# A change to a kernel

A Trainium2 kernel in raw Bass. Each change is traced through the code before it is run; then its result is given, and at the end why.

## The inputs

From the reference program:

~~~python
kernel_name = 'mk_early_fusion_d2_tok_img256_r4_3bea68'
~~~

The reference program's inputs, by name, type and shape:

~~~text
x: float32 [8, 3, 128, 128]
txt: float32 [8, 128, 64]
L0_tok_Wp: float32 [768, 64]
L0_tok_bp: float32 [64]
L0_tok_W1: float32 [2, 64]
L0_tok_b1: float32 [64]
L0_tok_W2: float32 [64, 64]
L0_tok_b2: float32 [64]
L0_attn_W_alpha: float32 [64, 64]
L0_attn_W_beta: float32 [64, 64]
L0_attn_W_unary: float32 [64, 64]
L0_attn_b_unary: float32 [64]
L0_attn_W_r: float32 [64, 64]
L0_ffn_ln1_w: float32 [64]
L0_ffn_ln2_w: float32 [64]
L0_ffn_wq: float32 [64, 64]
L0_ffn_wk: float32 [32, 64]
L0_ffn_wv: float32 [32, 64]
L0_ffn_wo: float32 [64, 64]
L0_ffn_router_w: float32 [8, 64]
L0_ffn_w1: float32 [8, 170, 64]
L0_ffn_w2: float32 [8, 64, 170]
L0_ffn_w3: float32 [8, 170, 64]
L1_attn_Wt: float32 [64, 32]
L1_attn_Wx: float32 [32, 64]
L1_attn_bh: float32 [32]
L1_attn_Wa: float32 [32, 1]
L1_attn_ba: float32 [1]
L1_ffn_Wr: float32 [64, 8]
L1_ffn_br: float32 [8]
L1_ffn_W1: float32 [8, 64, 128]
L1_ffn_b1: float32 [8, 128]
L1_ffn_W2: float32 [8, 128, 64]
L1_ffn_b2: float32 [8, 64]
L1_ffn_gamma: float32 [64]
L1_ffn_beta: float32 [64]
~~~

## The kernel

This version passes the check below. Parts that the changes do not touch are left out, as marked.

~~~python
from contextlib import ExitStack
import numpy as np
import concourse.bass as bass
from concourse import mybir
ALU = mybir.AluOpType
ACT = mybir.ActivationFunctionType
F32 = mybir.dt.float32
BF16 = mybir.dt.bfloat16
X = mybir.AxisListType.X
B = 8
CH, HW, PS = 3, 128, 16
NPS = HW // PS
NPATCH = NPS * NPS
TXT = 128
N = NPATCH + TXT
D = 64
P = N // 2
NT = 2 * B
TOK = B * N
KC = CH * PS * PS // 128
PAIRS = B // 2
CW = 2 * N
NH, NKV, HD = 4, 2, 16
NE, HID = 8, 170
HALL = NE * HID
MT = -(-HALL // 128)
MPAD = MT * 128
U = 32
IB = 128 // U
NCH = P // IB
RND = 8
FE = 128
CAP = float(-(-TOK * 5 // (4 * 8)))
NEG = -1e30
EARLY = 6
QK = (5, 0)
FILLS = 13
RSQ = {}
_at = 0
for _name, _n in (("z1", PAIRS), ("z2", PAIRS), ("xn", PAIRS), ("xr", 1), ("z3", PAIRS), ("z4", PAIRS), ("y", PAIRS)):
    RSQ[_name] = _at
    _at += _n
W64 = {}
_at = 0
for _name, _n in (("Wa", D), ("Wb", D), ("Wu", D + 1), ("WrT", D), ("ln1", 1), ("ln2", 1),
                  ("q", 128), ("k", 128), ("ks", 128), ("v", NKV * HD),
                  ("rw", NE), ("w1", HALL), ("w3", HALL),
                  ("wt", U), ("wx", 3 * U), ("e1", NE * FE), ("wr", NE)):
    W64[_name] = (_at, _n)
    _at += _n
NW64 = _at
C128 = {}
_at = 0
for _name, _n in (("ident", 128), ("qtab", N), ("cos", N), ("sin", N), ("head", NH), ("rank", NE), ("wo", D),
                  ("w2", MT * D), ("was", RND * U), ("ba", 1), ("bh", 1), ("gamma", D), ("beta", D),
                  ("e2", NE * D)):
# ... lines 57 to 59 left out
def early_fusion(nc, patches, wpatch, txt, w64_d, e1row, tok66, tok3, c128_d, b2_d, idb_d, sel_d, rep_d, mask_d, hot_d, out):
    qrows = nc.dram_tensor("qrows", (2, B, 3, P, U), BF16, kind="Internal").ap()
    with ExitStack() as ctx:
        def sb(name, shape, dt=F32):
            return ctx.enter_context(nc.sbuf_tensor(name, shape, dt))
        S = {n: ctx.enter_context(nc.semaphore(n)) for n in (
            "ld_x0", "ld_x1", "ld_txt", "ld_w64", "ld_row", "ld_c", "ld_tok", "ld_b", "ld_b2", "ld_hot", "st_q", "ld_q0", "ld_q", "st_out",
            "filled", "gc_ready", "gt_ready", "lnw_ready", "rep_ready",
            "dve", "ctr", "var", "veps", "rstd", "fo",
            "hid_mm", "hid", "emb_mm", "emb", "embT", "h0",
            "gmm",
            "z1", "zT_mm", "zT", "gv_mm", "v_sb", "zv_mm", "zv", "p_mm", "p_sb", "lo_mm", "hz1", "h1",
            "xn", "rr", "z2", "xT_mm", "xT", "v_mm", "vall", "qk_mm", "rope_cs", "keys", "headq", "vb", "s_mm", "nmax", "p_exp", "pnorm",
            "pt_mm", "pt_sb0", "pt_sb1", "y_mm", "y_sb0", "y_sb1", "pr_mm", "x2",
            "xr", "rT_mm", "rT", "lg_mm", "lg_max", "lg_exp", "wp3", "wT_mm", "wT", "up0_mm", "up_mm", "silu", "bw", "hh",
            "dn_mm", "ym", "ymT_mm", "h2",
            "z3", "aT_mm", "aT", "q_mm", "k_mm", "qp", "kb", "kp", "bld_mm", "tanh", "al_mm", "al_sb", "amax", "aexp", "pn",
            "pt2_mm", "pt2", "c_mm", "h3",
            "z4", "fT_mm", "fT", "msum", "rl_mm", "rl_max", "rl_exp", "ld_mm", "r2max", "r2exp", "e2exp",
            "wd", "zb", "hb", "wdT_mm", "wdT", "b2w_mm", "dg", "wB_mm", "bB_mm", "wbc", "w2s", "e1_mm", "gelu", "e2_mm", "oT",
            "o_mm", "y_out")}
        w64 = sb("w64", [128, NW64])
        c128 = sb("c128", [128, NC128])
        xP = sb("xP", [128, KC, B * NPATCH])
# ... lines 84 to 91 left out
        GT = sb("GT", [D, D])
        GC = sb("GC", [128, 2 * D])
        def w(name, lo=0, hi=None):
            at, n = W64[name]
            return w64[:, at + lo:at + (n if hi is None else hi)]
        def c(name):
            at, n = C128[name]
            return c128[:, at:at + n]
        ident = c("ident")
        H = sb("H", [P, NT, D])
        Z = sb("Z", [P, NT, D])
        Y = sb("Y", [P, NT, D])
        XN = sb("XN", [P, NT, D])
        HZ = sb("HZ", [P, NT, D])
        V = XN
        stat = sb("stat", [P, NT, 6])
        mv = sb("mv", [P, NT, 2])
        rstd = sb("rstd", [P, NT])
        mhalf = sb("mhalf", [P, NT])
        r2 = sb("r2", [P, NT])
        dg = sb("dg", [P, NT])
        TA = sb("TA", [128, TOK])
        TB = sb("TB", [128, TOK])
        embS = sb("embS", [D, B * NPATCH])
        ZV = sb("ZV", [D, B * D])
        PB = sb("PB", [128, B, D])
# ... lines 118 to 120 left out
        SP_ = sb("SP_", [128, 2, 2, NH, 3 * P])
# ... lines 122 to 125 left out
        PT = SP_[0:P, 1]
# ... lines 127 to 132 left out
        wp3 = sb("wp3", [P, NT, 3, NE], BF16)
        wT = sb("wT", [3 * NE, TOK], BF16)
        up_sb = sb("up_sb", [128, 3, 2, CW])
        silu, bw, hh = up_sb[:, 0], up_sb[:, 1], up_sb[:, 2]
        BW0 = SP_[:, :, :, :, :].rearrange("p a b c d -> p (a b c d)")[:, 0:MT * CW].rearrange("p (m n) -> p m n", m=MT)
        ym = sb("ym", [128, N])
        QA = up_sb[:, :, :, :].rearrange("p a b n -> p (a b n)")[:, 0:TOK]
        kcs = up_sb[:, 2, :, :]
        qp = sb("qp", [P, 2, B, 3, U], BF16)
        qr = sb("qr", [P, NT, U])
        kb = xP[0:3 * U, 0:3, :].rearrange("p k n -> p (k n)")
        khi = xP[0:3 * U, 3:5, :].rearrange("p k n -> p (k n)").bitcast(BF16)[:, 0:TOK]
        RH = sb("RH", [3 * U + 6, B, 2, N], BF16)
        LQ_ = sb("LQ_", [128, B, NCH, 128], BF16)
        LQ = LQ_[0:3 * U + 6]
        TH = SP_[:, :, :, :, :].rearrange("p a b c d -> p (a b c d)")[:, 0:12 * CW].rearrange("p (s j n) -> p s j n", s=4, j=3)
        AL = headq[:, 0, :].rearrange("p (a n) -> p a n", a=2)
# ... lines 150 to 164 left out
        ps = ctx.enter_context(nc.psum_tensor("ps", [128, 8, 512], F32))
        def bank(i, rows, *dims):
            n = 1
            for x in dims:
                n *= x
            v = ps[0:rows, i, 0:n]
            if len(dims) == 2:
                v = v.rearrange("p (a b) -> p a b", a=dims[0])
            if len(dims) == 3:
                v = v.rearrange("p (a b c) -> p a b c", a=dims[0], b=dims[1])
            return v
        def mm(out_, lhsT, rhs, start=True, stop=True, **k):
            return nc.tensor.matmul(out_, lhsT, rhs, start=start, stop=stop, **k)
        def bc(ap, n):
            return ap.unsqueeze(2).to_broadcast([ap.shape[0], ap.shape[1], n])
        def after(eng, name, n):
            if not isinstance(n, int) or n > 0:
                eng.wait_ge(S[name], n)
        block = ctx.enter_context(nc.Block())
        @block.sync
        def _(sp):
            for k in range(KC):
                sp.dma_start(xP[:, k, :], patches[:, k, :]).then_inc(S["ld_x0" if k < KC // 2 else "ld_x1"], 16)
            sp.dma_start(c128[:, :], c128_d).then_inc(S["ld_c"], 16)
            sp.wait_ge(S["qp"], 1)
            for half in range(2):
                sp.dma_start(qrows[half].rearrange("b a p u -> p (b a) u"),
                             qp[:, half, :, :, :].rearrange("p b a u -> p (b a) u")).then_inc(S["st_q"], 16)
            sp.wait_ge(S["st_q"], 32)
            for b in range(B):
                for half in range(2):
                    row = 3 * U + 3 * half
                    sp.dma_start(LQ[row:row + 3, b, :, :].rearrange("o c q -> o (c q)"),
                                 qrows[half, b].rearrange("a p u -> a (p u)")).then_inc(S["ld_q" if b else "ld_q0"], 16)
            for g in range(PAIRS):
                sp.wait_ge(S["y_out"], g + 1)
                for i in range(2):
                    sp.dma_start(out[2 * g:2 * g + 2, i * P:(i + 1) * P, :].rearrange("b p d -> p b d"),
                                 Y[:, 4 * g + i:4 * g + 4:2, :]).then_inc(S["st_out"], 16)
            sp.wait_ge(S["st_out"], 32 * PAIRS)
        @block.gpsimd
        def _(pool):
            pool.dma_start(idb[:, :], idb_d).then_inc(S["ld_b"], 16)
            pool.dma_start(rep[:, :], rep_d).then_inc(S["ld_b"], 16)
            pool.dma_start(sel[:, :], sel_d).then_inc(S["ld_b"], 16)
            pool.dma_start(mask[:, :], mask_d).then_inc(S["ld_b"], 16)
            pool.dma_start(RH[3 * U:3 * U + 6, :, :, :], hot_d).then_inc(S["ld_hot"], 16)
            fills = [(w64[D:128, :], 0.0), (GC[D:128, :], 0.0), (PB[D:128, :, :], 0.0), (TB[D:128, :], 0.0),
                     (ms[D:128, :], 0.0), (TA[D:128, :], 0.0),
                     (TA[D:D + 1, :], 1.0), (TB[D:D + 1, :], 1.0), (ms[D:D + 1, :], 1.0), (hid[D:D + 2, :], 1.0),
                     (ones[:, :], 1.0), (mhalf[:, :], -0.5), (Vall[:, :, :, :], 0.0)]
            for n, (ap, value) in enumerate(fills):
                if n:
                    pool.wait_ge(S["filled"], n)
                nc.gpsimd.memset(ap, value).then_inc(S["filled"], 1)
            pool.wait_ge(S["filled"], FILLS)
            pool.dma_start(w64[D:D + 1, W64["e1"][0]:NW64], e1row).then_inc(S["ld_row"], 16)
            def rsqrt(n, out_, in_, eps):
                pool.wait_ge(S["var"], n)
                nc.gpsimd.tensor_scalar(out_, in_, eps, None, ALU.add).then_inc(S["veps"], 1)
                pool.wait_ge(S["veps"], n)
                half = mhalf[:, 0:out_.shape[1]]
                nc.gpsimd.tensor_tensor(out_, out_, half, ALU.pow).then_inc(S["rstd"], 1)
            def layer_rstd(name, c):
                rsqrt(RSQ[name] + c + 1, rstd[:, 4 * c:4 * c + 4], mv[:, 4 * c:4 * c + 4, 1], 1e-5)
            for g in range(PAIRS):
                layer_rstd("z1", g)
            pool.wait_ge(S["z1"], PAIRS)
            nc.gpsimd.tensor_tensor(HZ[:, :, :], H[:, :, :], Z[:, :, :], ALU.add).then_inc(S["hz1"], 1)
            for g in range(PAIRS):
                layer_rstd("z2", g)
            for g in range(PAIRS):
                rsqrt(RSQ["xn"] + g + 1, r2[:, 4 * g:4 * g + 4], r2[:, 4 * g:4 * g + 4], 1e-6)
            for g in range(PAIRS):
                pool.wait_ge(S["rope_cs"], g + 1)
                nc.gpsimd.tensor_tensor(TB[:, g * CW:(g + 1) * CW], kcs[:, 0, :], kcs[:, 1, :], ALU.add
                                        ).then_inc(S["keys"], 1)
            def head_queries(g):
                after(pool, "s_mm", g * 2)
                nc.gpsimd.tensor_tensor(headq[:, :, :], QA[:, bass.ds(g * CW, CW)].unsqueeze(1).to_broadcast([128, NH, CW]),
                                        bc(c("head"), CW), ALU.mult).then_inc(S["headq"], 1)
            def values(g):
                after(pool, "y_mm", g * 2)
                nc.gpsimd.tensor_copy(Vb[:, :, :, :].rearrange("p t k e -> p (t k e)"),
                                      Vall[:, bass.ds(g * 4, 4), :, :].rearrange("p t k e -> p (t k e)")
                                      ).then_inc(S["vb"], 1)
            pool.wait_ge(S["keys"], PAIRS)
            head_queries(0)
            pool.wait_ge(S["vall"], 1)
            values(0)
            with pool.Fori(1, PAIRS) as g:
                head_queries(g)
                values(g)
            rsqrt(RSQ["xr"] + 1, r2[:, :], r2[:, :], 1e-6)
            for name in ("z3", "z4", "y"):
                for g in range(PAIRS):
                    layer_rstd(name, g)
        @block.scalar
        def _(act):
            act.dma_start(wpT[:, :, :], wpatch).then_inc(S["ld_tok"], 16)
            act.dma_start(t66[:, :], tok66).then_inc(S["ld_tok"], 16)
            act.dma_start(t3[:, :], tok3).then_inc(S["ld_tok"], 16)
            act.dma_start(w64[0:D, :], w64_d).then_inc(S["ld_w64"], 16)
            act.dma_start(H[NPATCH:P, 0:NT:2, :], txt[:, 0:P - NPATCH, :].rearrange("b p d -> p b d")
                          ).then_inc(S["ld_txt"], 16)
            act.dma_start(H[:, 1:NT:2, :], txt[:, P - NPATCH:TXT, :].rearrange("b p d -> p b d")
                          ).then_inc(S["ld_txt"], 16)
            act.dma_start(b2s[:, :], b2_d).then_inc(S["ld_b2"], 16)
            act.wait_ge(S["hid_mm"], 1)
            nc.scalar.activation(hid[0:D, :], bank(0, D, NPATCH), ACT.Relu).then_inc(S["hid"], 1)
            act.wait_ge(S["gmm"], 1)
            act.wait_ge(S["filled"], FILLS)
            nc.scalar.copy(GC[0:D, 0:D], bank(1, D, D))
            nc.scalar.copy(GC[0:D + 1, D:2 * D], bank(2, D + 1, D))
            nc.scalar.copy(GT[:, :], bank(3, D, D)).then_inc(S["gc_ready"], 1)
            act.wait_ge(S["emb_mm"], 1)
            nc.scalar.copy(embS[:, :], bank(4, D, B * NPATCH)).then_inc(S["emb"], 1)
            def feature_major(dst, done, ready):
                for g in range(PAIRS):
                    act.wait_ge(done, g + 1)
                    nc.scalar.copy(dst[0:D, g * CW:(g + 1) * CW], bank(g, D, CW)).then_inc(ready, 1)
            feature_major(TA, S["zT_mm"], S["zT"])
            for q in range(PAIRS):
                act.wait_ge(S["gv_mm"], q + 1)
                nc.scalar.copy(V[:, 4 * q:4 * q + 4, :], bank(4 + q, P, 4, 2 * D)[:, :, D:2 * D]).then_inc(S["v_sb"], 1)
            act.wait_ge(S["zv_mm"], 1)
            nc.scalar.copy(ZV[:, :], bank(0, D, B * D)).then_inc(S["zv"], 1)
            act.wait_ge(S["p_mm"], 1)
            nc.scalar.copy(PB[0:D, :, :], bank(1, D, B, D)).then_inc(S["p_sb"], 1)
            feature_major(TB, S["xT_mm"], S["xT"])
            act.wait_ge(S["v_mm"], 1)
            nc.scalar.copy(Vall[:, :, :, 0:HD].rearrange("p t k e -> p (t k) e"), bank(4, P, NT * NKV, HD)).then_inc(S["vall"], 1)
            act.wait_ge(S["vall"], 1)
            def exps(g):
                for i in range(2):
                    act.wait_ge(S["nmax"], g * 2 + (i + 1))
                    for h in range(NH):
                        nc.scalar.activation(Pex[:, i, h, 0:P], ps[0:P, 4 * i + h, 0:P], ACT.Exp,
                                             bias=nmx[:, i, 0, h:h + 1], scale=HD ** -0.5, accum_out=asum[:, i, 0, h:h + 1])
                        last = nc.scalar.activation(Pex[:, i, h, P:3 * P], ps[0:P, 4 * i + h, P:3 * P], ACT.Exp,
                                                    bias=nmx[:, i, 1, h:h + 1], scale=HD ** -0.5,
                                                    accum_out=asum[:, i, 1, h:h + 1])
                    last.then_inc(S["p_exp"], 1)
                act.wait_ge(S["pt_mm"], g * 2 + 2)
                nc.scalar.copy(PT[:, 1, :, :], ps[0:P, 4:8, 0:3 * P]).then_inc(S["pt_sb1"], 1)
                act.wait_ge(S["y_mm"], g * 2 + 2)
                nc.scalar.copy(yT[:, N:2 * N], ps[:, 4, 0:N]).then_inc(S["y_sb1"], 1)
            exps(0)
            with act.Fori(1, PAIRS) as g:
                exps(g)
            feature_major(TA, S["rT_mm"], S["rT"])
            act.wait_ge(S["lg_max"], 1)
            nc.scalar.activation(pr[:, :, :], lg[:, :, :], ACT.Exp).then_inc(S["lg_exp"], 1)
            def silu_of(g, m):
                rows = min(128, HALL - 128 * m)
                after(act, "bw", g * MT + max(m - 1, 0))
                nc.scalar.activation(silu[0:rows, m % 2, :], ps[0:rows, 3 * (m % 2), 0:CW],
                                     ACT.Silu).then_inc(S["silu"], 1)
            for m in range(MT):
                if m == EARLY:
                    act.wait_ge(S["wT_mm"], 1)
                    nc.scalar.copy(wT[:, :].rearrange("p (a b) -> p a b", a=2),
                                   ps[0:3 * NE, 5:7, :].bitcast(BF16)[:, :, 0:TOK // 2]).then_inc(S["wT"], 1)
                act.wait_ge(S["up0_mm"], m + 1)
                silu_of(0, m)
            def silus(g):
                for m in range(MT):
                    act.wait_ge(S["up_mm"], g * MT + (m + 1))
                    silu_of(g, m)
                    if m == 1:
                        out_ready(g - 1)
            def out_ready(g):
                act.wait_ge(S["dn_mm"], g * MT + MT)
                nc.scalar.copy(ym[:, :], bank(6, 128, N)).then_inc(S["ym"], 1)
            with act.Fori(1, PAIRS) as g:
                silus(g)
# ... lines 341 to 346 left out
            def softmax_exp(b):
                act.wait_ge(S["amax"], b + 1)
                for k in range(2):
                    last = nc.scalar.activation(AL[:, k, :], AL[:, k, :], ACT.Exp, bias=ast[:, k, 1:2],
                                                accum_out=ast[:, k, 2:3])
                last.then_inc(S["aexp"], 1)
            def tanhs(b):
                for r in range(RND):
                    act.wait_ge(S["bld_mm"], b * RND + (r + 1))
                    after(act, "al_mm", b * RND // 2 + r // 2 - 1)
                    nc.scalar.activation(TH[:, r % 4, :, :], ps[:, 3 * (r % 2):3 * (r % 2) + 3, 0:CW],
                                         ACT.Tanh).then_inc(S["tanh"], 1)
                    if r == 3 and b > 0:
                        softmax_exp(b - 1)
# ... lines 361 to 365 left out
            def gelus(g, experts=range(NE)):
                for e in experts:
                    act.wait_ge(S["e1_mm"], g * NE + (e + 1))
                    nc.scalar.activation(G1[:, g, e, :], ps[:, e % 4, 0:CW], ACT.Gelu).then_inc(S["gelu"], 1)
# ... lines 370 to 392 left out
        def _(dve):
            count = [0]
            def link(ins, base=0, beside=None):
                count[0] += 1
                ins.then_inc(S["dve"], 1)
                if beside is not None:
                    unweighted(beside)
                dve.wait_ge(S["dve"], base + count[0])
            V_ = nc.vector
            def stats(src, name, g):
                for t in range(4 * g, 4 * g + 4):
                    last = V_.bn_stats(stat[:, t, :], src[:, t, :])
                link(last)
                for t in range(4 * g, 4 * g + 4):
                    last = V_.bn_aggr(mv[:, t, :], stat[:, t, :])
                last.then_inc(S["var"], 1)
            def centre(src, dst, name, g):
                dve.wait_ge(S["var"], RSQ[name] + g + 1)
                t = slice(4 * g, 4 * g + 4)
                V_.tensor_tensor(dst[:, t, :], src[:, t, :], bc(mv[:, t, 0], D), ALU.subtract).then_inc(S["ctr"], 1)
            def scaled(dst, name, g):
                dve.wait_ge(S["rstd"], RSQ[name] + g + 1)
                dve.wait_ge(S["ctr"], CTR[name] + g + 1)
                t = slice(4 * g, 4 * g + 4)
                return V_.tensor_tensor(dst[:, t, :], dst[:, t, :], bc(rstd[:, t], D), ALU.mult)
            CTR = {name: k * PAIRS for k, name in enumerate(("z1", "z2", "z3", "z4", "y"))}
            def norm(src, dst, name, done, chunks=range(PAIRS)):
                ready = []
                for g in chunks:
                    stats(src, name, g)
                    centre(src, dst, name, g)
                    if ready:
                        scaled(dst, name, ready[-1]).then_inc(S[done], 1)
                    ready.append(g)
                scaled(dst, name, ready[-1]).then_inc(S[done], 1)
            dve.wait_ge(S["ld_w64"], 16)
            q0, v1 = W64["q"][0], W64["v"][0] + W64["v"][1]
            r0, w31 = W64["rw"][0], W64["w3"][0] + W64["w3"][1]
            V_.tensor_scalar(w64[0:D, q0:v1], w64[0:D, q0:v1], w("ln1")[0:D], None, ALU.mult)
            V_.tensor_scalar(w64[0:D, r0:w31], w64[0:D, r0:w31], w("ln2")[0:D], None, ALU.mult).then_inc(S["lnw_ready"], 1)
            dve.wait_ge(S["ld_b"], 64)
            V_.tensor_copy(LQ[0:3 * U, :, :, :].rearrange("p b c q -> p (b c) q"),
                           rep[:, :].unsqueeze(1).to_broadcast([3 * U, B * NCH, 128])).then_inc(S["rep_ready"], 1)
            dve.wait_ge(S["embT"], 1)
            V_.tensor_copy(H[0:NPATCH, 0:NT:2, :], bank(5, NPATCH, B, D)).then_inc(S["h0"], 1)
            dve.wait_ge(S["h0"], 1)
            dve.wait_ge(S["ld_txt"], 32)
            norm(H, Z, "z1", "z1")
            dve.wait_ge(S["z1"], PAIRS)
            for q in range(PAIRS):
                dve.wait_ge(S["v_sb"], q + 1)
                last = V_.tensor_tensor(Y[:, 4 * q:4 * q + 4, :], bank(4 + q, P, 4, 2 * D)[:, :, 0:D],
                                        Z[:, 4 * q:4 * q + 4, :], ALU.mult)
            link(last)
            link(V_.tensor_reduce(dg[:, :], Y[:, :, :], axis=X, op=ALU.add))
            link(V_.tensor_tensor(Y[:, :, :], V[:, :, :], bc(dg[:, :], D), ALU.mult))
            for q in range(2):
                dve.wait_ge(S["lo_mm"], q + 1)
                last = V_.tensor_tensor(Y[:, 8 * q:8 * q + 8, :], bank(2 + q, P, 8, D), Y[:, 8 * q:8 * q + 8, :],
                                        ALU.subtract)
            link(last)
            dve.wait_ge(S["hz1"], 1)
            V_.scalar_tensor_tensor(H[:, :, :], Y[:, :, :], 1.0 / N, HZ[:, :, :], ALU.mult, ALU.add).then_inc(S["h1"], 1)
            dve.wait_ge(S["h1"], 1)
            norm(H, Z, "z2", "z2")
            for g in range(PAIRS):
                t = slice(4 * g, 4 * g + 4)
                dve.wait_ge(S["z2"], g + 1)
                V_.tensor_tensor(r2[:, t], rstd[:, t], rstd[:, t], ALU.mult).then_inc(S["rr"], 1)
            for g in range(PAIRS):
                t = slice(4 * g, 4 * g + 4)
                dve.wait_ge(S["rr"], g + 1)
                V_.tensor_tensor(r2[:, t], r2[:, t], mv[:, t, 1], ALU.mult).then_inc(S["var"], 1)
            for g in range(PAIRS):
                t = slice(4 * g, 4 * g + 4)
                dve.wait_ge(S["rstd"], RSQ["xn"] + g + 1)
                V_.tensor_tensor(XN[:, t, :], Z[:, t, :], bc(r2[:, t], D), ALU.mult).then_inc(S["xn"], 1)
            for g in range(PAIRS):
                dve.wait_ge(S["qk_mm"], g + 1)
# ... lines 472 to 478 left out
            def maxima(g, i, base=0):
                dve.wait_ge(S["s_mm"], g * 2 + (i + 1))
                V_.tensor_reduce(nmx[:, i, 0, :], ps[0:P, 4 * i:4 * i + 4, 0:P], axis=X, op=ALU.max)
                link(V_.tensor_reduce(nmx[:, i, 1, :], ps[0:P, 4 * i:4 * i + 4, P:3 * P], axis=X, op=ALU.max), base)
                V_.tensor_scalar(nmx[:, i, :, :], nmx[:, i, :, :], -(HD ** -0.5), None, ALU.mult).then_inc(S["nmax"], 1)
            def divide(g, i, base=0):
                dve.wait_ge(S["p_exp"], g * 2 + (i + 1))
                link(V_.reciprocal(asum[:, i, :, :], asum[:, i, :, :]), base)
                V_.tensor_tensor(Pex[:, i, :, 0:P], Pex[:, i, :, 0:P], bc(asum[:, i, 0, :], P), ALU.mult)
                V_.tensor_tensor(Pex[:, i, :, P:3 * P], Pex[:, i, :, P:3 * P], bc(asum[:, i, 1, :], N),
                                 ALU.mult).then_inc(S["pnorm"], 1)
            def residual(g, i):
                dve.wait_ge(S["pr_mm"], g * 2 + (i + 1))
                V_.tensor_tensor(Y[:, bass.ds(g * 4 + 2 * i, 2), :], bank(4 * i + 2, P, 2, D),
                                 Z[:, bass.ds(g * 4 + 2 * i, 2), :], ALU.add).then_inc(S["x2"], 1)
            def probs_0(g):
                dve.wait_ge(S["pt_mm"], g * 2 + 1)
                V_.tensor_copy(PT[:, 0, :, :], ps[0:P, 0:4, 0:3 * P]).then_inc(S["pt_sb0"], 1)
            def rows_0(g):
                dve.wait_ge(S["y_mm"], g * 2 + 1)
                V_.tensor_copy(yT[:, 0:N], ps[:, 0, 0:N]).then_inc(S["y_sb0"], 1)
            maxima(0, 0)
            b0 = count[0]
            CHB = 4
# ... lines 503 to 519 left out
            count[0] = b0 + PAIRS * CHB - 1
            dve.wait_ge(S["x2"], 2 * PAIRS)
            link(V_.tensor_tensor(XN[:, :, :], Y[:, :, :], Y[:, :, :], ALU.mult))
            link(V_.tensor_reduce(r2[:, :], XN[:, :, :], axis=X, op=ALU.add))
            V_.tensor_scalar(r2[:, :], r2[:, :], 1.0 / D, None, ALU.mult).then_inc(S["var"], 1)
            dve.wait_ge(S["rstd"], RSQ["xr"] + 1)
            V_.tensor_tensor(XN[:, :, :], Y[:, :, :], bc(r2[:, :], D), ALU.mult).then_inc(S["xr"], 1)
            link(V_.tensor_tensor(H[:, :, :], H[:, :, :], Y[:, :, :], ALU.add))
            dve.wait_ge(S["lg_mm"], 1)
            link(V_.tensor_reduce(sm[:, 0, :], bank(4, P, NT, NE), axis=X, op=ALU.max))
            V_.tensor_tensor(lg[:, :, :], bank(4, P, NT, NE), bc(sm[:, 0, :], NE), ALU.subtract).then_inc(S["lg_max"], 1)
            dve.wait_ge(S["lg_exp"], 1)
            link(V_.tensor_reduce(sm[:, 1, :], pr[:, :, :], axis=X, op=ALU.add))
            link(V_.reciprocal(sm[:, 1, :], sm[:, 1, :]))
            link(V_.tensor_tensor(pr[:, :, :], pr[:, :, :], bc(sm[:, 1, :], NE), ALU.mult))
            def unweighted(m):
                rows = min(128, HALL - 128 * m)
                dve.wait_ge(S["silu"], m + 1)
                V_.tensor_tensor(BW0[0:rows, m, :], silu[0:rows, m % 2, :], ps[0:rows, 3 * (m % 2) + 1, 0:CW],
                                 ALU.mult).then_inc(S["bw"], 1)
            rank = c("rank")[0:P].unsqueeze(1).to_broadcast([P, NT, NE])
            def first_max(src, dst, s):
                link(V_.tensor_reduce(s, src, axis=X, op=ALU.max))
                link(V_.tensor_tensor(dst, src, bc(s, NE), ALU.is_equal))
                link(V_.tensor_tensor(dst, dst, rank, ALU.mult))
                link(V_.tensor_reduce(s, dst, axis=X, op=ALU.max))
                link(V_.tensor_tensor(dst, dst, bc(s, NE), ALU.is_equal))
# ... lines 547 to 554 left out
            link(V_.tensor_tensor(pr[:, :, :], pr[:, :, :], bc(sm[:, 0, :], NE), ALU.mult))
            def split3(src, hi, mid, lo, rest):
                link(V_.tensor_copy(hi, src))
                link(V_.tensor_tensor(rest, src, hi, ALU.subtract))
                link(V_.tensor_copy(mid, rest))
                return V_.tensor_tensor(lo, rest, mid, ALU.subtract)
            split3(pr[:, :, :], wp3[:, :, 0, :], wp3[:, :, 1, :], wp3[:, :, 2, :], lg[:, :, :]).then_inc(S["wp3"], 1)
            for m in range(3, MT):
                unweighted(m)
            def add_mixture(g):
                dve.wait_ge(S["ymT_mm"], g + 1)
                V_.tensor_tensor(H[:, bass.ds(g * 4, 4), :].rearrange("p (i h) d -> p i h d", i=2),
                                 H[:, bass.ds(g * 4, 4), :].rearrange("p (i h) d -> p i h d", i=2),
                                 bank(7, P, 2, 2, D).rearrange("p h i d -> p i h d"), ALU.add).then_inc(S["h2"], 1)
            def weighted_0(m):
                rows = min(128, HALL - 128 * m)
                dve.wait_ge(S["up_mm"], m + 1)
                after(dve, "dn_mm", max(m - 1, 0))
                V_.tensor_tensor(hh[0:rows, m % 2, :], BW0[0:rows, m, :], ps[0:rows, 3 * (m % 2) + 2, 0:CW],
                                 ALU.mult).then_inc(S["hh"], 1)
# ... lines 575 to 608 left out
                def seen(ap):
                    return ap[:, cols].rearrange("p (b n) -> p b n", b=2)
# ... lines 611 to 677 left out
            def first_max8(src, dst, s):
                link(V_.tensor_reduce(s, src, axis=X, op=ALU.max))
                link(V_.tensor_scalar(dst, src, s, None, ALU.is_equal))
                link(V_.tensor_tensor(dst, dst, c("rank")[0:B], ALU.mult))
                link(V_.tensor_reduce(rs[:, 4:5], dst, axis=X, op=ALU.max))
                link(V_.tensor_scalar(dst, dst, rs[:, 4:5], None, ALU.is_equal))
# ... lines 684 to 700 left out
            def scale_weights(b):
                V_.tensor_tensor(W2S[:, b, :, :], c("e2").rearrange("p (e d) -> p e d", e=NE),
                                 bc(wBC[:, b, :], D), ALU.mult).then_inc(S["w2s"], 1)
# ... lines 704 to 716 left out
            def with_residual(g):
                dve.wait_ge(S["o_mm"], g + 1)
                V_.tensor_tensor(Y[:, 4 * g:4 * g + 4, :].rearrange("p (i h) d -> p i h d", i=2),
                                 Z[:, 4 * g:4 * g + 4, :].rearrange("p (i h) d -> p i h d", i=2),
                                 bank(6 + g % 2, P, 2, 2, D).rearrange("p h i d -> p i h d"), ALU.add).then_inc(S["fo"], 1)
            def marked(ins):
                count[0] += 1
                ins.then_inc(S["dve"], 1)
                return count[0]
# ... lines 726 to 751 left out
        def _(pe):
# ... lines 753 to 774 left out
            def transposes(src, ready, done, each=True):
                for g in range(PAIRS):
                    pe.wait_ge(ready, g + 1 if each else 1)
                    for t in range(4):
                        last = nc.tensor.transpose(bank(g, D, 4, P)[:, t, :], src[:, 4 * g + t, :], ident[0:P, 0:P])
                    last.then_inc(done, 1)
# ... lines 781 to 816 left out
            def scores(g, i):
                if i == 0:
                    pe.wait_ge(S["headq"], g + 1)
                after(pe, "x2", g * 2 + (i - 1))
                for h in range(NH):
                    for t in range(2):
                        a = i * N + t * P
                        mm(ps[0:P, 4 * i + h, t * P:t * P + (t + 1) * P], headq[:, h, a:a + P],
                           TB[:, bass.ds(g * CW + i * N, (t + 1) * P)], stop=False, skip_group_check=True)
                        last = mm(ps[0:P, 4 * i + h, 2 * t * P:(2 * t + 1) * P], idb[0:P, 0:P], mask[:, :],
                                  start=False, skip_group_check=True)
                last.then_inc(S["s_mm"], 1)
            def probs_to_keys(g, i):
                pe.wait_ge(S["pnorm"], g * 2 + (i + 1))
                for h in range(NH):
                    for at in (0, P, 2 * P):
                        last = nc.tensor.transpose(ps[0:P, 4 * i + h, at:at + P], Pex[:, i, h, at:at + P],
                                                   ident[0:P, 0:P])
                last.then_inc(S["pt_mm"], 1)
            def weigh(g, i):
                if i == 0:
                    pe.wait_ge(S["vb"], g + 1)
                pe.wait_ge(S["pt_sb1" if i else "pt_sb0"], g + 1)
                for t in range(2):
                    for h in range(NH):
                        last = mm(ps[32 * h:32 * h + 32, 4 * i, t * P:N], Vb[:, 2 * i + t, h // 2, :],
                                  PT[:, i, h, 2 * P * t:2 * P + P * t], start=(t == 0), stop=(t == 1),
                                  skip_group_check=True)
                last.then_inc(S["y_mm"], 1)
                pe.wait_ge(S["y_sb1" if i else "y_sb0"], g + 1)
                for t in range(2):
                    a = i * N + t * P
                    last = mm(bank(4 * i + 2, P, 2, D)[:, t, :], yT[:, a:a + P], c("wo"))
                last.then_inc(S["pr_mm"], 1)
# ... lines 851 to 854 left out
            def attend(g):
                probs_to_keys(g, 0)
                weigh(g, 0)
                probs_to_keys(g, 1)
                scores(g + 1, 0)
                weigh(g, 1)
                scores(g + 1, 1)
            attend(0)
            with pe.Fori(1, PAIRS - 1) as g:
                attend(g)
            for i in range(2):
                probs_to_keys(PAIRS - 1, i)
                weigh(PAIRS - 1, i)
            transposes(XN, S["xr"], S["rT_mm"], each=False)
            pe.wait_ge(S["rT"], PAIRS)
            for t in range(NT):
                last = mm(bank(4, P, NT, NE)[:, t, :], TA[:, t * P:(t + 1) * P], w("rw"))
            last.then_inc(S["lg_mm"], 1)
            def up(g, m):
                rows = min(128, HALL - 128 * m)
                bk = 3 * (m % 2)
                before = g * MT + max(m - 1, 0)
                rhs = TA[:, bass.ds(g * CW, CW)]
                after(pe, "silu", before)
                mm(ps[0:rows, bk, 0:CW], w("w1", 128 * m, 128 * m + rows), rhs)
                after(pe, "bw", before)
                return mm(ps[0:rows, bk + 1, 0:CW], w("w3", 128 * m, 128 * m + rows), rhs)
            def spread_weights(g, m):
                rows = min(128, HALL - 128 * m)
                mm(ps[0:rows, 3 * (m % 2) + 2, 0:CW], sel[:, 128 * m:128 * m + rows],
                   wT[:, bass.ds(g * CW, CW)]).then_inc(S["up_mm"], 1)
            def down(g, m):
                rows = min(128, HALL - 128 * m)
                pe.wait_ge(S["hh"], g * MT + (m + 1))
                if m == 0:
                    after(pe, "ym", g)
                w2 = c("w2").rearrange("p (m d) -> p m d", m=MT)[0:rows, m, :]
                for i in range(2):
                    last = mm(ps[64 * i:64 * i + 64, 6, 0:N], w2, hh[0:rows, m % 2, i * N:(i + 1) * N],
                              start=(m == 0), stop=(m == MT - 1), skip_group_check=True)
                last.then_inc(S["dn_mm"], 1)
            def to_tokens(g):
                pe.wait_ge(S["ym"], g + 1)
                for t in range(2):
                    last = nc.tensor.transpose(bank(7, P, 2, 2 * D)[:, t, :], ym[:, t * P:(t + 1) * P], ident)
                last.then_inc(S["ymT_mm"], 1)
            pe.wait_ge(S["lg_max"], 1)
            for m in range(MT):
                if m == EARLY:
                    pe.wait_ge(S["wp3"], 1)
                    pe.wait_ge(S["ld_b"], 64)
                    for t in range(NT):
                        dst = ps[0:3 * NE, 5 + t // 8, :].bitcast(BF16)[:, (t % 8) * P:(t % 8 + 1) * P]
                        last = nc.tensor.transpose(dst, wp3[:, t, :, :].rearrange("p a e -> p (a e)"), idb[0:P, 0:P])
                    last.then_inc(S["wT_mm"], 1)
                up(0, m).then_inc(S["up0_mm"], 1)
            pe.wait_ge(S["wT"], 1)
            for m in range(MT):
                if m >= 2:
                    down(0, m - 2)
                spread_weights(0, m)
            def mixture(g):
                down(g - 1, MT - 2)
                for m in range(MT):
                    up(g, m)
                    if m == 0:
                        down(g - 1, MT - 1)
                    if m >= 2:
                        down(g, m - 2)
                    spread_weights(g, m)
                    if m == 4:
                        to_tokens(g - 1)
# ... lines 927 to 938 left out
            for g in range(1, PAIRS):
                mm(bank(g, 3 * U, CW), w("wx"), TB[:, g * CW:(g + 1) * CW]).then_inc(S["k_mm"], 1)
            pe.wait_ge(S["ld_hot"], 16)
            pe.wait_ge(S["rep_ready"], 1)
            pe.wait_ge(S["kb"], PAIRS)
            was = c("was").rearrange("p (r u) -> p r u", r=RND)
            def build(b, r):
                after(pe, "tanh", b * RND + (r - 1))
                for j in range(3):
                    last = mm(ps[:, 3 * (r % 2) + j, 0:CW],
                              LQ[:, bass.ds(b, 1), RND * j + r, :].rearrange("p o q -> p (o q)"),
                              RH[:, bass.ds(b, 1), :, :].rearrange("p o s n -> p (o s n)"))
                last.then_inc(S["bld_mm"], 1)
            def contract(b, r):
                pe.wait_ge(S["tanh"], b * RND + (r + 2))
                if r == 0:
                    after(pe, "al_sb", b)
                for k, n in ((0, 0), (0, 1), (0, 2), (0, 3), (0, 4), (0, 5), (1, 2), (1, 3), (1, 0), (1, 1), (1, 4), (1, 5)):
                    quadrant = (n + 2 * k) % 4 if n > 3 else n
                    j, half = n % 3, n // 3
                    last = mm(ps[32 * quadrant:32 * quadrant + 32, 6, N * (n // 4):N * (n // 4) + N], was[:, r + k, :],
                              TH[:, (r + k) % 4, j, half * N:(half + 1) * N], start=(r + k == 0 and n < 4),
                              stop=(r + k >= RND - 2), skip_group_check=True)
                last.then_inc(S["al_mm"], 1)
            def keys_first(b):
                pe.wait_ge(S["pn"], b + 1)
                for t in range(2):
                    for k in range(2):
                        last = nc.tensor.transpose(bank(7, P, 2, 256)[:, t, 128 * k:128 * k + 128],
                                                   AL[:, k, t * P:(t + 1) * P], ident)
                last.then_inc(S["pt2_mm"], 1)
            def values(b):
                pe.wait_ge(S["pt2"], b + 1)
                for q in range(2):
                    for t in range(2):
                        last = mm(bank(7, P, 2, D)[:, q, :], PT2[:, t, q * P:(q + 1) * P],
                                  Z[:, bass.ds(b * 2 + t, 1), :].rearrange("p o d -> p (o d)"),
                                  start=(t == 0), stop=(t == 1))
                last.then_inc(S["c_mm"], 1)
# ... lines 978 to 1002 left out
            def hidden(g, experts=range(NE)):
                for e in experts:
                    after(pe, "gelu", g * NE + (e - 3))
                    mm(ps[:, e % 4, 0:CW], w("e1", e * FE, (e + 1) * FE), TA[:, g * CW:(g + 1) * CW]
                       ).then_inc(S["e1_mm"], 1)
# ... lines 1008 to 1028 left out
            def mix(g):
                after(pe, "oT", g - 1)
                for i in range(2):
                    pe.wait_ge(S["w2s"], g * 2 + i + 1)
                    for e in range(NE):
                        last = mm(ps[64 * i:64 * i + 64, 4 + g % 2, 0:N], W2S[:, 2 * g + i, e, :],
                                  G1[:, g, e, i * N:(i + 1) * N],
                                  start=(e == 0), stop=(e == NE - 1), skip_group_check=True)
                last.then_inc(S["e2_mm"], 1)
            def mixed_to_tokens(g):
                pe.wait_ge(S["oT"], g + 1)
                after(pe, "fo", g - 1)
                for t in range(2):
                    last = nc.tensor.transpose(bank(6 + g % 2, P, 2, 2 * D)[:, t, :], oT[:, g % 2, t * P:(t + 1) * P],
                                               ident)
                last.then_inc(S["o_mm"], 1)
# ... lines 1045 to 1050 left out
_ARGS = ("patches", "wpatch", "txt", "w64", "e1row", "tok66", "tok3", "c128", "b2", "idb", "sel", "rep", "mask", "hot")
def _layout(x, txt, L0_tok_Wp, L0_tok_bp, L0_tok_W1, L0_tok_b1, L0_tok_W2, L0_tok_b2, L0_attn_W_alpha,
# ... lines 1053 to 1058 left out
    def zeros(*s):
        return np.zeros(s, f)
    xp = a(x).reshape(B, CH, NPS, PS, NPS, PS).transpose(1, 3, 5, 0, 2, 4).reshape(KC, 128, B * NPATCH)
# ... lines 1062 to 1064 left out
    def heads(wt, per, halves):
        o = zeros(D, 128)
        for h in range(NH):
            rows = wt[(h // per) * HD:(h // per + 1) * HD]
            for n, swap in enumerate(halves):
                at = 32 * h + n * HD
                o[:, at:at + HD] = (np.concatenate([rows[HD // 2:], rows[:HD // 2]]) if swap else rows).T
        return o
    cols = {"Wa": a(L0_attn_W_alpha), "Wb": a(L0_attn_W_beta),
            "Wu": np.concatenate([a(L0_attn_W_unary), a(L0_attn_b_unary)[:, None]], 1), "WrT": a(L0_attn_W_r).T,
            "ln1": a(L0_ffn_ln1_w)[:, None], "ln2": a(L0_ffn_ln2_w)[:, None],
            "q": heads(wq, 1, (0, 1)), "k": heads(wk, NH // NKV, (0, 0)), "ks": heads(wk, NH // NKV, (1, 1)), "v": a(L0_ffn_wv).T, "rw": a(L0_ffn_router_w).T,
            "w1": a(L0_ffn_w1).reshape(HALL, D).T, "w3": a(L0_ffn_w3).reshape(HALL, D).T,
            "wt": a(L1_attn_Wt), "wx": np.concatenate([a(L1_attn_Wx).T] * 3, 1),
# ... lines 1079 to 1087 left out
    half = 2 * NH
    cos = np.tile(np.cos(ang), (half, 1))
    sin = np.tile(np.sin(ang) * np.where(np.arange(HD) < HD // 2, -1, 1)[:, None], (half, 1))
# ... lines 1091 to 1120 left out
def kernel(**inputs):
# ... lines 1122 to 1126 left out
    for name in _ARGS:
        arrays[f"in_{name}_dram"] = d[name]
        args.append(nc.dram_tensor(f"in_{name}_dram", d[name].shape, mybir.dt.from_np(d[name].dtype),
                                   kind="ExternalInput").ap())
    args.append(nc.dram_tensor("out_dram", (B, N, D), F32, kind="ExternalOutput").ap())
# ... lines 1132 to 1135 left out
~~~

## The check

Each version is built for the chip and then run in the instruction-level simulator with its race detector on. The run must end, and the outputs must be finite and agree with the reference within bounds. A version can fail by a data race, a semaphore race, a deadlock, NaN or inf, wrong values, a read of memory that it has not written, or a refusal by the build. The simulator fills memory that was never written with NaN and refuses most reads of bytes that still belong to an earlier tile.

## Change 1, to the kernel above

~~~diff
--- before.py
+++ after.py
@@ -42,9 +42,9 @@
     _at += _n
 W64 = {}
 _at = 0
-for _name, _n in (("Wa", D), ("Wb", D), ("Wu", D + 1), ("WrT", D), ("ln1", 1), ("ln2", 1),
+for _name, _n in (("Wa", D), ("Wb", D), ("Wu", D + 1), ("WrT", D), ("ln1", 1),
                   ("q", 128), ("k", 128), ("ks", 128), ("v", NKV * HD),
-                  ("rw", NE), ("w1", HALL), ("w3", HALL),
+                  ("rw", NE), ("w1", HALL), ("w3", HALL), ("ln2", 1),
                   ("wt", U), ("wx", 3 * U), ("e1", NE * FE), ("wr", NE)):
     W64[_name] = (_at, _n)
     _at += _n
@@ -63,15 +63,15 @@
         def sb(name, shape, dt=F32):
             return ctx.enter_context(nc.sbuf_tensor(name, shape, dt))
         S = {n: ctx.enter_context(nc.semaphore(n)) for n in (
-            "ld_x0", "ld_x1", "ld_txt", "ld_w64", "ld_row", "ld_c", "ld_tok", "ld_b", "ld_b2", "ld_hot", "st_q", "ld_q0", "ld_q", "st_out",
-            "filled", "gc_ready", "gt_ready", "lnw_ready", "rep_ready",
+            "ld_x0", "ld_x1", "ld_txt", "ld_w64", "ld_dup", "ld_row", "ld_c", "ld_tok", "ld_b", "ld_b2", "ld_hot", "st_q", "ld_q0", "ld_q", "st_out",
+            "filled", "gc_ready", "gt_ready", "lnw_ready", "rep_ready", "dup_scaled", "w_lead", "w_rest", "w_mid", "w_parts",
             "dve", "ctr", "var", "veps", "rstd", "fo",
             "hid_mm", "hid", "emb_mm", "emb", "embT", "h0",
             "gmm",
             "z1", "zT_mm", "zT", "gv_mm", "v_sb", "zv_mm", "zv", "p_mm", "p_sb", "lo_mm", "hz1", "h1",
             "xn", "rr", "z2", "xT_mm", "xT", "v_mm", "vall", "qk_mm", "rope_cs", "keys", "headq", "vb", "s_mm", "nmax", "p_exp", "pnorm",
             "pt_mm", "pt_sb0", "pt_sb1", "y_mm", "y_sb0", "y_sb1", "pr_mm", "x2",
-            "xr", "rT_mm", "rT", "lg_mm", "lg_max", "lg_exp", "wp3", "wT_mm", "wT", "up0_mm", "up_mm", "silu", "bw", "hh",
+            "xr", "rT_mm", "rT", "x_parts", "lg_mm", "lg_max", "lg_exp", "wp3", "wT_mm", "wT", "up0_mm", "up_mm", "silu", "bw", "hh",
             "dn_mm", "ym", "ymT_mm", "h2",
             "z3", "aT_mm", "aT", "q_mm", "k_mm", "qp", "kb", "kp", "bld_mm", "tanh", "al_mm", "al_sb", "amax", "aexp", "pn",
             "pt2_mm", "pt2", "c_mm", "h3",
@@ -101,8 +101,9 @@
         H = sb("H", [P, NT, D])
         Z = sb("Z", [P, NT, D])
         Y = sb("Y", [P, NT, D])
-        XN = sb("XN", [P, NT, D])
-        HZ = sb("HZ", [P, NT, D])
+        XH = sb("XH", [P, 2, NT, D])
+        XN, HZ = XH[:, 0], XH[:, 1]
+        XR = XH[:, :, :, :].rearrange("p a t d -> p (a t d)").rearrange("p (t a d) -> p t a d", a=2, d=D)
         V = XN
         stat = sb("stat", [P, NT, 6])
         mv = sb("mv", [P, NT, 2])
@@ -138,6 +139,11 @@
         ym = sb("ym", [128, N])
         QA = up_sb[:, :, :, :].rearrange("p a b n -> p (a b n)")[:, 0:TOK]
         kcs = up_sb[:, 2, :, :]
+        WUP = w64[:, W64["w1"][0]:W64["w3"][0] + W64["w3"][1]]
+        W12 = sb("W12", [128, 2 * HALL], BF16)
+        W13 = sb("W13", [128, 2 * HALL], BF16)
+        x3 = xP[:, :, :].rearrange("p k n -> p (k n)").bitcast(BF16)[:, 0:3 * TOK].rearrange("p (a n) -> p a n", a=3)
+        X11, X22, X31 = x3[:, 0, :], x3[:, 1, :], x3[:, 2, :]
         qp = sb("qp", [P, 2, B, 3, U], BF16)
         qr = sb("qr", [P, NT, U])
         kb = xP[0:3 * U, 0:3, :].rearrange("p k n -> p (k n)")
@@ -186,6 +192,9 @@
             for k in range(KC):
                 sp.dma_start(xP[:, k, :], patches[:, k, :]).then_inc(S["ld_x0" if k < KC // 2 else "ld_x1"], 16)
             sp.dma_start(c128[:, :], c128_d).then_inc(S["ld_c"], 16)
+            sp.wait_ge(S["filled"], FILLS)
+            at, n = W64["w1"][0], 2 * HALL + 1
+            sp.dma_start(w64[D:128, at:at + n], w64_d[:, at:at + n]).then_inc(S["ld_dup"], 16)
             sp.wait_ge(S["qp"], 1)
             for half in range(2):
                 sp.dma_start(qrows[half].rearrange("b a p u -> p (b a) u"),
@@ -235,6 +244,10 @@
                 layer_rstd("z2", g)
             for g in range(PAIRS):
                 rsqrt(RSQ["xn"] + g + 1, r2[:, 4 * g:4 * g + 4], r2[:, 4 * g:4 * g + 4], 1e-6)
+            pool.wait_ge(S["rstd"], RSQ["xn"] + PAIRS)
+            pool.wait_ge(S["w_lead"], 2)
+            nc.gpsimd.tensor_tensor(WUP[D:128], WUP[D:128], W12[D:128, :], ALU.subtract).then_inc(S["w_rest"], 1)
+            pool.wait_ge(S["w_rest"], 1)
             for g in range(PAIRS):
                 pool.wait_ge(S["rope_cs"], g + 1)
                 nc.gpsimd.tensor_tensor(TB[:, g * CW:(g + 1) * CW], kcs[:, 0, :], kcs[:, 1, :], ALU.add
@@ -252,6 +265,10 @@
             head_queries(0)
             pool.wait_ge(S["vall"], 1)
             values(0)
+            pool.wait_ge(S["vb"], 1)
+            pool.wait_ge(S["w_mid"], 1)
+            nc.gpsimd.tensor_tensor(W13[D:128, :], WUP[D:128], W12[D:128, :], ALU.subtract).then_inc(S["w_parts"], 1)
+            pool.wait_ge(S["w_parts"], 1)
             with pool.Fori(1, PAIRS) as g:
                 head_queries(g)
                 values(g)
@@ -291,7 +308,13 @@
             nc.scalar.copy(ZV[:, :], bank(0, D, B * D)).then_inc(S["zv"], 1)
             act.wait_ge(S["p_mm"], 1)
             nc.scalar.copy(PB[0:D, :, :], bank(1, D, B, D)).then_inc(S["p_sb"], 1)
+            act.wait_ge(S["lnw_ready"], 1)
+            act.wait_ge(S["dup_scaled"], 1)
+            nc.scalar.copy(W12[:, :], WUP).then_inc(S["w_lead"], 1)
+            nc.scalar.copy(W13[0:D, :], WUP[0:D]).then_inc(S["w_lead"], 1)
             feature_major(TB, S["xT_mm"], S["xT"])
+            act.wait_ge(S["w_rest"], 1)
+            nc.scalar.copy(W12[D:128, :], WUP[D:128]).then_inc(S["w_mid"], 1)
             act.wait_ge(S["v_mm"], 1)
             nc.scalar.copy(Vall[:, :, :, 0:HD].rearrange("p t k e -> p (t k) e"), bank(4, P, NT * NKV, HD)).then_inc(S["vall"], 1)
             act.wait_ge(S["vall"], 1)
@@ -312,7 +335,10 @@
             exps(0)
             with act.Fori(1, PAIRS) as g:
                 exps(g)
-            feature_major(TA, S["rT_mm"], S["rT"])
+            for g in range(PAIRS):
+                act.wait_ge(S["rT_mm"], g + 1)
+                nc.scalar.copy(TA[0:D, g * CW:(g + 1) * CW], bank(g, D, CW))
+                nc.scalar.copy(X11[:, g * CW:(g + 1) * CW], bank(g, 128, CW)).then_inc(S["rT"], 1)
             act.wait_ge(S["lg_max"], 1)
             nc.scalar.activation(pr[:, :, :], lg[:, :, :], ACT.Exp).then_inc(S["lg_exp"], 1)
             def silu_of(g, m):
@@ -446,6 +472,8 @@
             link(last)
             link(V_.tensor_reduce(dg[:, :], Y[:, :, :], axis=X, op=ALU.add))
             link(V_.tensor_tensor(Y[:, :, :], V[:, :, :], bc(dg[:, :], D), ALU.mult))
+            dve.wait_ge(S["ld_dup"], 16)
+            V_.tensor_scalar(WUP[D:128], WUP[D:128], w("ln2")[D:128], None, ALU.mult).then_inc(S["dup_scaled"], 1)
             for q in range(2):
                 dve.wait_ge(S["lo_mm"], q + 1)
                 last = V_.tensor_tensor(Y[:, 8 * q:8 * q + 8, :], bank(2 + q, P, 8, D), Y[:, 8 * q:8 * q + 8, :],
@@ -523,8 +551,20 @@
             link(V_.tensor_reduce(r2[:, :], XN[:, :, :], axis=X, op=ALU.add))
             V_.tensor_scalar(r2[:, :], r2[:, :], 1.0 / D, None, ALU.mult).then_inc(S["var"], 1)
             dve.wait_ge(S["rstd"], RSQ["xr"] + 1)
-            V_.tensor_tensor(XN[:, :, :], Y[:, :, :], bc(r2[:, :], D), ALU.mult).then_inc(S["xr"], 1)
+            for g in range(PAIRS):
+                t = slice(4 * g, 4 * g + 4)
+                for half in range(2):
+                    last = V_.tensor_tensor(XR[:, t, half, :], Y[:, t, :], bc(r2[:, t], D), ALU.mult)
+                last.then_inc(S["xr"], 1)
             link(V_.tensor_tensor(H[:, :, :], H[:, :, :], Y[:, :, :], ALU.add))
+            for g in range(PAIRS):
+                cols = slice(g * CW, (g + 1) * CW)
+                rest = hh[:, g % 2, :]
+                dve.wait_ge(S["rT"], g + 1)
+                link(V_.tensor_tensor(rest, bank(g, 128, CW), X11[:, cols], ALU.subtract))
+                V_.tensor_copy(X31[D:128, cols], X11[D:128, cols])
+                link(V_.tensor_copy(X22[:, cols], rest))
+                V_.tensor_tensor(X31[0:D, cols], rest[0:D], X22[0:D, cols], ALU.subtract).then_inc(S["x_parts"], 1)
             dve.wait_ge(S["lg_mm"], 1)
             link(V_.tensor_reduce(sm[:, 0, :], bank(4, P, NT, NE), axis=X, op=ALU.max))
             V_.tensor_tensor(lg[:, :, :], bank(4, P, NT, NE), bc(sm[:, 0, :], NE), ALU.subtract).then_inc(S["lg_max"], 1)
@@ -865,7 +905,12 @@
             for i in range(2):
                 probs_to_keys(PAIRS - 1, i)
                 weigh(PAIRS - 1, i)
-            transposes(XN, S["xr"], S["rT_mm"], each=False)
+            for g in range(PAIRS):
+                pe.wait_ge(S["xr"], g + 1)
+                for t in range(4):
+                    last = nc.tensor.transpose(bank(g, 128, 4, P)[:, t, :],
+                                               XR[:, 4 * g + t, :, :].rearrange("p a d -> p (a d)"), ident[0:P, 0:P])
+                last.then_inc(S["rT_mm"], 1)
             pe.wait_ge(S["rT"], PAIRS)
             for t in range(NT):
                 last = mm(bank(4, P, NT, NE)[:, t, :], TA[:, t * P:(t + 1) * P], w("rw"))
@@ -874,11 +919,13 @@
                 rows = min(128, HALL - 128 * m)
                 bk = 3 * (m % 2)
                 before = g * MT + max(m - 1, 0)
-                rhs = TA[:, bass.ds(g * CW, CW)]
-                after(pe, "silu", before)
-                mm(ps[0:rows, bk, 0:CW], w("w1", 128 * m, 128 * m + rows), rhs)
-                after(pe, "bw", before)
-                return mm(ps[0:rows, bk + 1, 0:CW], w("w3", 128 * m, 128 * m + rows), rhs)
+                for k, freed in ((0, "silu"), (1, "bw")):
+                    after(pe, freed, before)
+                    cols = slice(k * HALL + 128 * m, k * HALL + 128 * m + rows)
+                    for n, (wp, xp) in enumerate(((W12, X11), (W12, X22), (W13, X31))):
+                        last = mm(ps[0:rows, bk + k, 0:CW], wp[:, cols], xp[:, bass.ds(g * CW, CW)],
+                                  start=(n == 0), stop=(n == 2))
+                return last
             def spread_weights(g, m):
                 rows = min(128, HALL - 128 * m)
                 mm(ps[0:rows, 3 * (m % 2) + 2, 0:CW], sel[:, 128 * m:128 * m + rows],
@@ -899,6 +946,8 @@
                     last = nc.tensor.transpose(bank(7, P, 2, 2 * D)[:, t, :], ym[:, t * P:(t + 1) * P], ident)
                 last.then_inc(S["ymT_mm"], 1)
             pe.wait_ge(S["lg_max"], 1)
+            pe.wait_ge(S["x_parts"], PAIRS)
+            pe.wait_ge(S["w_parts"], 1)
             for m in range(MT):
                 if m == EARLY:
                     pe.wait_ge(S["wp3"], 1)
~~~

### Trace

1. The hunks in order.
   - W64: `ln2` moves from before `q` to just after `w3`. The total width is unchanged.
   - Semaphores: adds `ld_dup, dup_scaled, w_lead, w_rest, w_mid, w_parts, x_parts`.
   - XN and HZ become halves of XH. XR is a (t, a, d) view over both.
   - Adds WUP (a view of w64), W12 and W13 (bf16 [128, 2720]), and x3/X11/X22/X31 (bf16 views of xP).
   - SP: a DMA into w64[64:128], w1 to ln2.
   - Pool: two subtracts.
   - ACT: two copies before xT, one after it. The rT stage now writes TA and X11.
   - DVE: scales WUP[64:128], writes XR in four chunks, and adds a split loop using hh as scratch.
   - PE: 128-row transposes into banks 0-3. `up` becomes three bf16 matmuls per output, and two waits come before the up loop.

2. Column layout. Does the ln2 scaling still cover only weights? N=192, P=96, NT=16, TOK=1536, CW=384, HALL=1360, MT=11. `w64[0:D, r0:w31]` runs from rw to the end of w3, and rw, w1 and w3 stay adjacent. ln2 sits at column w31, outside the range. `q0:v1` is still q, k, ks, v. The host placement of columns is in `_layout`, whose assembling line is left out; the printed part is a dict keyed by name. Nothing printed shows placement by the old order.

3. The duplicate load. `at, n = W64["w1"][0], 2 * HALL + 1` gives 2721 columns: 1360 + 1360 + 1, ending with ln2. The destination has 64 partitions. The source `w64_d[:, ...]` has D=64 rows, as the ACT load into `w64[0:D, :]` shows. The memset of w64[64:128] is ordered by `sp.wait_ge(S["filled"], FILLS)`; the fills list has 13 entries. The e1row DMA writes row 64 from e1 onward, and e1 follows ln2, wt and wx, so the columns are disjoint. Matmuls that use all 128 rows of w64 with `rw` still meet zeros below row 64, since at starts at w1.

4. Scaling. `dve.wait_ge(S["ld_dup"], 16)` precedes the multiply, and 16 is the full count of one DMA on its own semaphore. WUP[64:128] and w("ln2")[64:128] both start at partition 64, and ln2's upper copy came with the DMA. ACT waits for lnw_ready (rows 0-63) and dup_scaled (rows 64-127) before reading WUP.

5. Weight split by hand.
   - ACT: W12 = bf16(W) on 128 rows, then W13[0:64] = bf16(W). w_lead reaches 2.
   - Pool, after w_lead 2: WUP[64:128] = W - W1. w_rest = 1.
   - ACT, after w_rest: W12[64:128] = bf16(rest) = W2. w_mid = 1.
   - Pool, after w_mid: W13[64:128] = rest - W2 = W3. w_parts = 1.
   
   Is Pool's read of its own earlier write safe? It is guarded by `pool.wait_ge(S["w_rest"], 1)`. ACT's overwrite of W12[64:128] follows Pool's read through w_rest. Pool touches only SBUF here.

6. Can these waits form a cycle? Pool waits for w_lead after its xn rsqrt work. ACT gives w_lead after p_sb and dup_scaled. DVE gives dup_scaled before its lo_mm wait, needing only v_sb and ld_dup. SP needs only the fills for ld_dup. ACT next runs the TB feature copies, which need PE and xn. The xn stage needs Pool's rstd, already issued before the w_lead wait. ACT then waits for w_rest, which Pool can give with no ACT work beyond w_lead. ACT's vall follows, and Pool's values(0) uses it. Pool's w_mid wait comes after ACT has passed that point. No ring appears. The wait `RSQ["xn"] + PAIRS` is 8+4=12, exactly the rsqrts issued by then; xr then uses 13.

7. XH aliasing. XR tile t occupies elements 128t to 128t+127; tiles 0-7 cover XN and tiles 8-15 cover HZ. HZ is last read by DVE's h1 instruction, followed by `dve.wait_ge(S["h1"], 1)`. XN's square is read by the r2 reduce, which is inside `link`. Both close before the first XR write. The old PE reads of XN for xT and, as V, for zv precede x2, on which DVE waits. XR[:, 4g+t] is 96 by 128, its transpose is 128 by 96, and four fill 384 fp32 columns of a bank, under 512.

8. rT stage, g=0: xr=1, PE fills bank 0, rT_mm=1. ACT copies to TA[0:64] and X11, and rT=1 comes from the second copy; ACT is strict FIFO. DVE then reads bank 0 after rT 1, while PE may write bank 1 or 2 and ACT reads bank 1. At g=3 they touch bank 3 in the same order. Can DVE and ACT meet in one bank? DVE waits `rT` g+1, signalled after ACT's last read of that bank. The logits go to bank 4. Before `up` writes bank 0, PE waits x_parts=4, so DVE's reads have ended.

9. Scratch hh. up_sb[:, 2] is also kcs, last read by Pool for keys; headq, scores and x2 follow that. QA is the first 1536 elements, up_sb[:, 0:2], disjoint from hh. At g=2 the slot of g=0 is rewritten. The g=0 reader ran before the g=1 instructions that are linked and waited for, and VectorE's queue is strict FIFO, so it is finished. Within a trip, rest is linked before X22 reads it, and X22 is linked before X31 reads it. X31[64:128] is copied from X11 before that second link. The instruction `rest` has one PSUM input and one SBUF input, which is legal. The `link` calls advance count by one each in straight-line code after `count[0]` is reset, so their thresholds stay consistent.

10. xP as storage. It holds 6144 bf16 elements per partition; x3 uses 4608. The patches are consumed long before. kb and khi reuse xP, but the k matmuls are issued after all `up` calls on PE and kb follows k_mm. Other views of xP in left-out lines cannot be judged.

11. Arithmetic of `up`. W12·X11 = W1x1+W2x1; W12·X22 = W1x2+W2x2; W13·X31 = W1x3+W3x1. These are the leading terms of a three-way bf16 split, so the result is near fp32. start is on n=0 and stop on n=2, and the k=0 and k=1 groups lie in different banks (bk, bk+1). m=0 has rows 128; m=10 has rows 80, columns 1280-1359 and 2640-2719, the end of W12. The first write to bk still waits silu, and to bk+1 waits bw. The return value is the last matmul, which increments up0_mm. The router still reads fp32 TA, so expert choice is untouched.

12. Cover for PE's reads. W13[0:64] and W12[0:64] reach PE through w_lead, Pool and w_parts. W12[64:128] reaches it through w_mid and w_parts. X11, X22 and X31 are covered by x_parts. All 128 rows are written.

13. Space. W12 and W13 add 10880 bytes per partition. Several allocations are left out, so the total cannot be formed. Semaphores stay under the 256 on the core, of which some are reserved.

14. Weighing. No printed line leads to a fault. The riskiest access is PE's overwrite of banks 0-1 by `up(0, 0)` while DVE might still read the transposes; `pe.wait_ge(S["x_parts"], PAIRS)` closes it. The remaining doubts are the unseen column assembly and the SBUF total. The forecast is that the version passes.

Verdict before the run: it passes the check (chance of passing: 86 in 100).

### Result

The version passed the check.

## Why change 1 passed

A near version failed with a data race:

~~~text
RaceCondition: Serialization hazard (Pool instruction with Q7 core 4 reading SBUF partitions 64-79 then Pool instruction with Q7 core 0 reading SBUF partitions 64-79): the earlier instruction is Pool instruction #49 and engine Pool is only synchronized with Pool instructions through #48 when the current instruction issues; two Q7 cores both reading, or both writing, the same 16 SBUF partitions at the same time can corrupt data and hang the Pool engine (seen on trn2 hardware). Make the Pool engine wait for the earlier instruction's completion before it issues the current one.
Earlier instruction:
[cut]
~~~

From that version to this one:

~~~diff
--- before.py
+++ after.py
@@ -245,6 +245,8 @@
             for g in range(PAIRS):
                 rsqrt(RSQ["xn"] + g + 1, r2[:, 4 * g:4 * g + 4], r2[:, 4 * g:4 * g + 4], 1e-6)
+            pool.wait_ge(S["rstd"], RSQ["xn"] + PAIRS)
             pool.wait_ge(S["w_lead"], 2)
             nc.gpsimd.tensor_tensor(WUP[D:128], WUP[D:128], W12[D:128, :], ALU.subtract).then_inc(S["w_rest"], 1)
+            pool.wait_ge(S["w_rest"], 1)
             for g in range(PAIRS):
                 pool.wait_ge(S["rope_cs"], g + 1)
@@ -264,6 +266,8 @@
             pool.wait_ge(S["vall"], 1)
             values(0)
+            pool.wait_ge(S["vb"], 1)
             pool.wait_ge(S["w_mid"], 1)
             nc.gpsimd.tensor_tensor(W13[D:128, :], WUP[D:128], W12[D:128, :], ALU.subtract).then_inc(S["w_parts"], 1)
+            pool.wait_ge(S["w_parts"], 1)
             with pool.Fori(1, PAIRS) as g:
                 head_queries(g)
~~~

Pool's new subtracts use `WUP[D:128]`, an operand starting at partition 64, so core 0 handles 64-79. Pool's neighbouring work, such as the `r2` pow and the `Vb` copy, starts at partition 0 on 96 rows, so core 4 handles 64-79. The deciding rule comes from the message: two Q7 cores reading, or both writing, the same 16 partitions can corrupt data and hang the engine. The skill's GPSIMD page adds that consecutive Pool instructions are no barrier between cores.

The near version lacked four Pool waits. Its message has core 4 first and core 0 second, which is an earlier start-0 instruction followed by a start-64 subtract. The pair is likely the last `xn` pow and the first subtract. `veps` covers only the add before that pow, which matches "synchronized … through #48" with #49 outstanding. The `w_lead` wait does not cover the pow either, since ACT signals it without waiting for `xn`.

`pool.wait_ge(S["rstd"], RSQ["xn"] + PAIRS)`, value 12, closes that pair. `pool.wait_ge(S["vb"], 1)` closes the like place before the second subtract. The waits on `w_rest` and `w_parts` guard the opposite direction, core 0 and then core 4. No printed run tests any of the four alone.

On a chip. No chip run of this version is shown, and a pass in the simulator leaves that open.

The trace in hindsight. The forecast was right, but no step tested the real risk, the change of start partition between Pool instructions. Step 5 closed Pool's own write and read with `w_rest`. Step 6 counted the `rstd` wait correctly as 12 but used it only in the deadlock check. The `vb` wait was never named, and step 14 ranked a PSUM access as riskiest.

Step 6 is false in "needing only v_sb and ld_dup": DVE's queue also passes `ld_w64`, `ld_b`, `embT`, `ld_txt`, `rstd` and others first. None of them depends on `w_lead`, so the conclusion stands.

The pass settles the doubts on column assembly (step 2), other `xP` views (step 10) and SBUF space (step 13), all resting on left-out lines.

To carry over. When a change puts a Pool compute instruction whose operands start at partition 64 among ones that start at 0, map Q7 cores from each start and check for a completion wait on both sides of it, even where the two only read or touch different tensors.
